# A change to a kernel

A Trainium2 kernel in raw Bass. Each change is traced through the code before it is run; then its result is given, and at the end why.

## The inputs

The reference program's inputs, by name, type and shape:

~~~text
x: float32 [8, 64, 512]
ctx_2048: float32 [8, 1601, 512]
L0_xattn_ln_w: float32 [512]
L0_xattn_ln_b: float32 [512]
L0_xattn_wq: float32 [2048, 512]
L0_xattn_wq_scale: float32 []
L0_xattn_q_in_scale: float32 [512]
L0_xattn_wqx: float32 [2048, 512]
L0_xattn_wqx_scale: float32 []
L0_xattn_qx_in_scale: float32 [512]
L0_xattn_wk: float32 [1024, 512]
L0_xattn_wk_scale: float32 []
L0_xattn_k_in_scale: float32 [512]
L0_xattn_wv: float32 [1024, 512]
L0_xattn_wv_scale: float32 []
L0_xattn_v_in_scale: float32 [512]
L0_xattn_w_kv_x: float32 [2048, 512]
L0_xattn_qln_w: float32 [128]
L0_xattn_qln_b: float32 [128]
L0_xattn_kln_w: float32 [128]
L0_xattn_kln_b: float32 [128]
L0_xattn_qxln_w: float32 [128]
L0_xattn_qxln_b: float32 [128]
L0_xattn_kxln_w: float32 [128]
L0_xattn_kxln_b: float32 [128]
L0_xattn_wproj: float32 [512, 4096]
L0_xattn_proj_w_scale: float32 []
L0_xattn_proj_in_scale: float32 []
L0_xattn_proj_smooth: float32 [4096]
L0_attn_gamma: float32 [512]
L0_attn_beta: float32 [512]
L0_attn_W1: float32 [128, 512]
L0_attn_b1: float32 [128]
L0_attn_W2: float32 [64, 128]
L0_attn_b2: float32 [64]
L0_attn_W3: float32 [1, 64]
L0_attn_b3: float32 [1]
L0_attn_Wqkv: float32 [192, 512]
L0_attn_bqkv: float32 [192]
L0_attn_Wout: float32 [512, 64]
L0_attn_bout: float32 [512]
L0_ffn_w1: float32 [2048, 512]
L0_ffn_b1: float32 [2048]
L0_ffn_w2: float32 [512, 2048]
L0_ffn_b2: float32 [512]
~~~

## The kernel

This version passes the check below. Parts that the changes do not touch are left out, as marked.

~~~python
from contextlib import ExitStack
import concourse.bass as bass
from concourse import mybir
P = 128
F32 = mybir.dt.float32
F32R = mybir.dt.float32r
BF16 = mybir.dt.bfloat16
FP8 = mybir.dt.float8e4
ALU = mybir.AluOpType
ACT = mybir.ActivationFunctionType
AX = mybir.AxisListType
EPS = 1e-5
SCALE = float(P) ** -0.5
ds = bass.ds
def cross_attention(nc, sems, ctx_t, ctx_n, q_dram, row_dram, wk_dram, wv_dram, rstd_dram, out_dram, ident_dram):
    B, SK, E = ctx_n.shape
    KP = ctx_t.shape[3]
    G = q_dram.shape[1]
    C = E // P
    NT = -(-SK // P)
    LAST = SK - (NT - 1) * P
    NG = -(-NT // 4)
    THIRD = KP // 3
    CH = [(0, 402), (402, 400), (802, 400), (1202, 400)]
    T0 = 3 * C
    PIECES = T0 + NT
    RING = 5
    assert KP % 6 == 0 and KP == CH[-1][0] + CH[-1][1] and PIECES % RING == 0 and G % 2 == 0
    NSTEP = B * G
    PE, DVE, ACT_, POOL, SP = nc.tensor, nc.vector, nc.scalar, nc.gpsimd, nc.sync
    with ExitStack() as stack:
        def sb(name, shape, dt=F32):
            return stack.enter_context(nc.sbuf_tensor(name, shape, dt))
        def ps(name, shape):
            return stack.enter_context(nc.psum_tensor(name, shape, F32))
        def sem(name):
            return sems.enter_context(nc.semaphore(name))
# ... lines 38 to 108 left out
        def wait(eng, s, value):
            if not (isinstance(value, int) and value <= 0):
                eng.wait_ge(s, value)
                if not isinstance(value, int) and eng in (SP, POOL):
                    eng.sem_inc(s_carry[eng], 1)
        def hi_engine(k):
            return ACT_
        def lo_engine(k):
            return DVE
        def upto(engine_of, eng, k):
            return sum(engine_of(i) is eng for i in range(k + 1))
        def wait_split(eng, b, k):
            for who, s in s_lo.items():
                wait(eng, s, b * upto(lo_engine, who, PIECES - 1) + upto(lo_engine, who, k))
        def load_piece(b, k):
            bb, kk = (b, k - RING) if k >= RING else (b - 1, k - RING + PIECES)
            who = lo_engine(kk)
            wait(SP, s_lo[who], bb * upto(lo_engine, who, PIECES - 1) + upto(lo_engine, who, kk))
            if k < T0:
                third, c = divmod(k, C)
                src, dst = ctx_t[b, c, :, third * THIRD:(third + 1) * THIRD], stage[:, k % RING, :]
            else:
                t = k - T0
                rows = P if t < NT - 1 else LAST
                src, dst = ctx_n[b, t * P:t * P + rows, :], stage[0:rows, k % RING, 0:E]
            SP.dma_start(dst, src).then_inc(s_stage[k % RING], 16)
        def load_wk(n, g):
            wait(SP, s_wk, n)
            SP.dma_start(wk_raw[:], wk_dram[:, g, :, :]).then_inc(s_wkin, 16)
        def load_wv(n, g):
            wait(SP, s_wv, n)
            SP.dma_start(wv_raw[:], wv_dram[:, :, g * P:(g + 1) * P]).then_inc(s_wvin, 16)
        def load_q(n, b, g):
            wait(SP, s_q, n - 1)
            wait(SP, s_bias, n - 1)
            SP.dma_start(q_raw[:, g % 2, 0:P], q_dram[b, g, :, :]).then_inc(s_qin[g % 2], 16)
            SP.dma_start(q_raw[:, g % 2, P:P + 1], row_dram[b, g, :].rearrange("(r a) -> r a", a=1)).then_inc(s_qin[g % 2], 16)
# ... lines 146 to 167 left out
        def split_wk(n, g):
            wait(POOL, s_wkin, 16 * (n + 1))
            wait(POOL, s_kx, 4 * (n - 1))
            POOL.tensor_scalar(wk_hi[:, g % 2, :, :], wk_raw[:], 1.0, None, ALU.mult).then_inc(s_wkh, 1)
            wait(POOL, s_wkh, n + 1)
            POOL.tensor_tensor(wk_lo[:, g % 2, :, :], wk_raw[:], wk_hi[:, g % 2, :, :].bitcast(F32),
                               ALU.subtract).then_inc(s_wk, 1)
        def split_wv(n):
            wait(POOL, s_wvin, 16 * (n + 1))
            wait(POOL, s_o, n)
            POOL.tensor_copy(wv_hi[:], wv_raw[:]).then_inc(s_wvh, 1)
            wait(POOL, s_wvh, n + 1)
            POOL.tensor_tensor(wv_lo[:], wv_raw[:], wv_hi[:].bitcast(F32), ALU.subtract).then_inc(s_wv, 1)
        def split_q(n, b, g):
            nth = b * (G // 2) + g // 2 + 1
            wait(POOL, s_qin[g % 2], 32 * nth)
            wait(POOL, s_sc, 4 * n)
            q = q_raw[:, g % 2, 0:P]
            POOL.tensor_copy(q_hi[:], q).then_inc(s_qh, 1)
            wait(POOL, s_qh, n + 1)
            POOL.tensor_tensor(q_lo[:], q, q_hi[:].bitcast(F32), ALU.subtract).then_inc(s_q, 1)
# ... lines 189 to 218 left out
        def c_par(j):
            return j % 2
        def key_squares(n, j):
# ... lines 222 to 226 left out
            PE.matmul(ssq_ps[:, 0:w], ones_r[:], sq_lo[:, c_par(j), 0:w],
                      start=False, stop=True).then_inc(s_ssq, 1)
            wait(ACT_, s_ssq, c + 1)
            if j == 0:
# ... lines 231 to 233 left out
        def key_rstd(n, b, g):
            wait(ACT_, s_ssqe, 4 * (n + 1))
            wait(ACT_, s_var, n)
            ACT_.dma_start(ssq_col[:], ssq_row[0:1, :]).then_inc(s_col, 16)
            wait(POOL, s_col, 16 * (n + 1))
            wait(POOL, s_pow, n)
            POOL.tensor_scalar(var_col[:], ssq_col[:], EPS, None, ALU.add).then_inc(s_var, 1)
            wait(POOL, s_var, n + 1)
            wait(POOL, s_rst, 16 * n)
            POOL.tensor_tensor(rstd_col[:], var_col[:], minus_half[:], ALU.pow).then_inc(s_pow, 1)
            wait(POOL, s_pow, n + 1)
            POOL.dma_start(rstd_dram[b, g, :].rearrange("(p t) -> p t", p=P), rstd_col[:]).then_inc(s_rst, 16)
        def spread_rstd(n, b, g):
            wait(SP, s_rst, 16 * (n + 1))
            wait(SP, s_ttr, 4 * n)
            SP.dma_start(rstd_bc[:], rstd_dram[b, g, 0:KP].partition_broadcast(P)).then_inc(s_bc, 16)
        def scores(n, g, j):
# ... lines 251 to 258 left out
            PE.matmul(out, q_hi[:], kx_lo[:, g % 2, c0:c0 + w], start=False, stop=False)
            PE.matmul(out, q_lo[:], kx_hi[:, g % 2, c0:c0 + w], start=False, stop=True).then_inc(s_sc, 1)
            v = min(w, SK - c0)
            if j == 0:
# ... lines 263 to 266 left out
            DVE.tensor_tensor_reduce(prob[:, c0:c0 + v], sc_ps[:, c_par(j), 0:v], rstd_bc[:, c0:c0 + v],
                                     1.0, -3.0e38, ALU.mult, ALU.max, chunk_max[:, j:j + 1]).then_inc(s_ttr, 1)
        def softmax_bias(n, g):
            row_term = q_raw[:, g % 2, P:P + 1]
            wait(DVE, s_ttr, 4 * (n + 1))
            wait(DVE, s_q, n + 1)
            DVE.tensor_reduce(row_max[:], chunk_max[:], AX.X, ALU.max).then_inc(s_max, 1)
            wait(DVE, s_max, n + 1)
            DVE.tensor_scalar(neg_bias[:], row_max[:], row_term, -SCALE, ALU.add, ALU.mult).then_inc(s_neg, 1)
            wait(DVE, s_neg, n + 1)
            wait(DVE, s_exp, n)
            DVE.scalar_tensor_tensor(exp_bias[:], row_term, SCALE, neg_bias[:], ALU.mult,
                                     ALU.add).then_inc(s_bias, 1)
        def exponentials(n):
            wait(ACT_, s_bias, n + 1)
            wait(ACT_, s_inv, n)
            ACT_.activation(prob[:, 0:SK], prob[:, 0:SK], ACT.Exp, bias=exp_bias[:, 0:1], scale=SCALE,
                            accum_out=row_sum[:]).then_inc(s_exp, 1)
        def tiles(t):
            return range(4 * t, min(4 * t + 4, NT))
# ... lines 287 to 320 left out
        def value_norm(n):
            wait(DVE, s_exp, n + 1)
            wait(DVE, s_ue, n)
            DVE.reciprocal(inv_sum[:], row_sum[:]).then_inc(s_inv, 1)
            wait(ACT_, s_inv, n + 1)
            wait(ACT_, s_u, NG * (n + 1))
            wait(ACT_, s_utr, n)
            ACT_.activation(u_sb[:], u_ps[:], ACT.Copy, scale=inv_sum[:, 0:1]).then_inc(s_ue, 1)
        def value_t(n):
            wait(PE, s_ue, n + 1)
            wait(PE, s_ptl, NG * n + 3)
            for i in range(C):
                mm = PE.transpose(t_ps[:, 0, i * P:(i + 1) * P], u_sb[:, i * P:(i + 1) * P], ident[:])
            mm.then_inc(s_utr, 1)
            src = t_ps[:, 0, :].rearrange("p (i r) -> p i r", i=C)
            wait(ACT_, s_utr, n + 1)
            wait(ACT_, s_o, n)
            ACT_.activation(ut_hi[:], src, ACT.Copy).then_inc(s_uth, 1)
            wait(DVE, s_uth, n + 1)
            DVE.tensor_tensor(ut_lo[:], src, ut_hi[:].bitcast(F32), ALU.subtract).then_inc(s_utl, 1)
        def output(n, b, g):
            wait(PE, s_utl, n + 1)
            wait(PE, s_wv, n + 1)
            wait(PE, s_ptl, NG * n + 4)
            for i in range(C):
                for m, (lhs, rhs) in enumerate(((wv_hi, ut_hi), (wv_hi, ut_lo), (wv_lo, ut_hi))):
                    mm = PE.matmul(t_ps[:, 1, 0:P], lhs[:, i, :], rhs[:, i, :],
                                   start=(i == 0 and m == 0), stop=(i == C - 1 and m == 2))
            mm.then_inc(s_o, 1)
            wait(DVE, s_o, n + 1)
            wait(DVE, s_out[g % 2], 16 * (b * (G // 2) + g // 2))
            DVE.tensor_copy(o_sb[:, g % 2, :], t_ps[:, 1, 0:P]).then_inc(s_oe, 1)
            wait(SP, s_oe, n + 1)
            S = P // 2
            dst = out_dram[16 + 2 * g:18 + 2 * g, :, :].rearrange("h d s -> d h s")[:, :, ds(b * S, S)]
            SP.dma_start(dst, o_sb[:, g % 2, :].rearrange("d (h s) -> d h s", h=2)).then_inc(s_out[g % 2], 16)
        def step(b, g, first=0, last=3):
# ... lines 358 to 374 left out
            left = list(left)
            def refill(place):
                for _ in range(min(at.get(place, 0), len(left))):
                    kk = left.pop(0)
                    split_piece(whose, kk)
                    if kk + RING < PIECES:
                        load_piece(whose, kk + RING)
# ... lines 382 to 474 left out
class Line:
    def __init__(self, nc, stack, n_dma=32):
        self.of = {e: stack.enter_context(nc.semaphore(f"line_{n}")) for n, e in
                   (("pe", nc.tensor), ("dve", nc.vector), ("act", nc.scalar), ("pool", nc.gpsimd))}
        self.count = {e: 0 for e in self.of}
        self.dma_sems = [stack.enter_context(nc.semaphore(f"line_dma{i}")) for i in range(n_dma)]
        self.dma_count = [0] * n_dma
        self.n_dma = 0
        self.met = {}
    def did(self, eng, ins):
        self.count[eng] += 1
        ins.then_inc(self.of[eng], 1)
        return self.of[eng], self.count[eng]
    def need(self, eng, *marks):
        for mark in marks:
            if mark is None:
                continue
            s, v = mark
            if self.met.get((eng, s), 0) < v:
                eng.wait_ge(s, v)
                self.met[eng, s] = v
    def dma(self, queue, out, in_, *marks):
        i = self.n_dma % len(self.dma_sems)
        self.n_dma += 1
        s = self.dma_sems[i]
        self.need(queue, *marks)
        if self.dma_count[i]:
            self.need(queue, (s, 16 * self.dma_count[i]))
        self.dma_count[i] += 1
        queue.dma_start(out, in_).then_inc(s, 16)
        return s, 16 * self.dma_count[i]
    def drain(self, *queues):
        for q in queues:
            for s, n in zip(self.dma_sems, self.dma_count):
                if n:
                    self.need(q, (s, 16 * n))
COLS = {}
N_COLS = 0
# ... lines 513 to 518 left out
ROWS = {}
N_ROWS = 0
# ... lines 521 to 524 left out
class Tokens:
    def __init__(self, nc, line, stack, dram, tag):
        self.nc, self.line, self.dram = nc, line, dram
        sb = lambda name, shape, dt=F32: stack.enter_context(nc.sbuf_tensor(f"{name}_{tag}", shape, dt))
        self.cols = sb("cols", [P, N_COLS])
        self.rows = sb("rows", [P, N_ROWS])
        self.ident = sb("ident", [P, P])
        self.const = [line.dma(nc.sync, self.cols[:], dram["cols"]),
                      line.dma(nc.sync, self.rows[:], dram["rows"][0, :].partition_broadcast(P)),
                      line.dma(nc.sync, self.ident[:], dram["ident"])]
        self.minus_half = sb("minus_half_t", [P, 4])
        line.need(nc.gpsimd, line.did(nc.gpsimd, nc.gpsimd.memset(self.minus_half[:], -0.5)))
    def col(self, name, i=0):
        a = COLS[name][0] + i
        return self.cols[:, a:a + 1]
    def row(self, name):
        a, b = ROWS[name]
        return self.rows[:, a:b]
    def layernorm(self, pool, src, dst, mark):
        nc, line = self.nc, self.line
        stats, mv, ve, rstd = pool
        V, G = nc.vector, nc.gpsimd
        line.need(V, mark)
        for t in range(4):
            m = line.did(V, V.bn_stats(stats[:, t, :], src[:, t, :]))
            line.need(V, m)
            m = line.did(V, V.bn_aggr(mv[:, t, :], stats[:, t, :]))
        line.need(G, m)
        m = line.did(G, G.tensor_scalar(ve[:], mv[:, :, 1], EPS, None, ALU.add))
        line.need(G, m)
        m = line.did(G, G.tensor_tensor(rstd[:], ve[:], self.minus_half[:], ALU.pow))
        line.need(V, m)
        for t in range(4):
            m = line.did(V, V.tensor_scalar(dst[:, t, :], src[:, t, :], mv[:, t, 0:1], rstd[:, t:t + 1],
                                            ALU.subtract, ALU.mult))
        return m
    def norm_pool(self, stack, tag):
        sb = lambda name, shape: stack.enter_context(self.nc.sbuf_tensor(f"{name}_{tag}", shape, F32))
        return sb("stats", [P, 4, 6]), sb("mv", [P, 4, 2]), sb("ve", [P, 4]), sb("rstd", [P, 4])
    def to_features(self, src, dst, banks, mark, scale=None, shift=None):
        nc, line = self.nc, self.line
        line.need(nc.tensor, mark, *self.const)
        line.need(nc.scalar, *self.const)
        free = [None] * len(banks)
        for c in range(4):
            bank = banks[c % len(banks)]
            line.need(nc.tensor, free[c % len(banks)])
            for t in range(4):
                ins = nc.tensor.transpose(bank[:, t * P:(t + 1) * P], src[:, t, c * P:(c + 1) * P], self.ident[:])
            m = line.did(nc.tensor, ins)
            line.need(nc.scalar, m)
            if scale is None:
                ins = nc.scalar.activation(dst[:, c, :], bank[:], ACT.Copy)
            else:
                ins = nc.scalar.activation(dst[:, c, :], bank[:], ACT.Identity,
                                           scale=self.col(scale, c), bias=self.col(shift, c))
            m = free[c % len(banks)] = line.did(nc.scalar, ins)
        return m
    def quantize_steps(self, tmp, src, recip, dst, dst_free, *marks):
        nc, line = self.nc, self.line
        V, A = nc.vector, nc.scalar
# ... lines 586 to 605 left out
    def quant_tmp(self, stack, tag):
        sb = lambda name, dt: stack.enter_context(self.nc.sbuf_tensor(f"{name}_{tag}", [P, 4, 512], dt))
        return (sb("t1", F32), sb("t2", BF16), sb("c2", BF16), sb("a8", FP8), sb("h8", FP8), sb("g8", FP8),
                sb("d", BF16))
def project_tokens(nc, line, tk):
    dram = tk.dram
    PE, V, A, G, SP = nc.tensor, nc.vector, nc.scalar, nc.gpsimd, nc.sync
    need, did, dma = line.need, line.did, line.dma
    with ExitStack() as stack:
        sb = lambda name, shape, dt=F32: stack.enter_context(nc.sbuf_tensor(name, shape, dt))
        ps = lambda name, shape: stack.enter_context(nc.psum_tensor(name, shape, F32))
# ... lines 617 to 626 left out
        with ExitStack() as inner:
            x_sb = inner.enter_context(nc.sbuf_tensor("x_a", [P, 4, 512], F32))
            x1 = inner.enter_context(nc.sbuf_tensor("x1_a", [P, 4, 512], F32))
# ... lines 630 to 660 left out
        landed = {}
        def load_block(n):
            w, _, _, _, i = blocks[n]
            landed[n] = dma(SP, w_raw[:, n % 2, :, :],
                            dram[w].rearrange("(c p) o -> p c o", p=P)[:, :, 512 * i:512 * i + 512], used_raw[n % 2])
# ... lines 666 to 671 left out
        row_free, rows_stored = [None] * 2, []
        quant_of, xq_free, split, at = {}, [None, None], {}, {}
        prev_qx, stored, row_terms = [], [], []
        def quantize(n):
            w, sc, head, kind, blk = blocks[n]
            if sc in quant_of:
                return
            slot = len(quant_of) % 2
            quant_of[sc] = None
            for m in tk.quantize_steps(tmp, lnT, recip[:, 4 * sc:4 * sc + 4], xq[:, slot, :, :], xq_free[slot]):
                quant_of[sc] = (slot, m)
                yield m
        def weights_high(n, c):
            r, sc = n % 2, blocks[n][1]
            need(A, landed[n], used_w[r])
            split[n, c] = did(A, A.activation(w_hi[:, r, c, :], w_raw[:, r, c, :], ACT.Copy,
                                              scale=w_sc[:, 4 * sc + c:4 * sc + c + 1]))
        def weights_low(n, c):
            r, sc = n % 2, blocks[n][1]
            need(V, landed[n], used_w[r], split[n, c])
            split[n] = used_raw[r] = did(V, V.scalar_tensor_tensor(
                w_lo[:, r, c, :], w_raw[:, r, c, :], w_sc[:, 4 * sc + c:4 * sc + c + 1],
                w_hi[:, r, c, :].bitcast(F32), ALU.mult, ALU.subtract))
            if c == 3 and n + 2 < len(blocks):
                load_block(n + 2)
# ... lines 697 to 837 left out
        def scores(i):
            t, gh = units[i]
            u, bank = i % 2, mm_ps[:, i % 2, :]
            need(PE, mm_free[u])
            for gi in range(4):
                g = 4 * gh + gi
                for b2 in range(2):
                    tok = slice(t * P + b2 * 64, t * P + b2 * 64 + 64)
                    ins = PE.matmul(bank[:, (2 * gi + b2) * 64:(2 * gi + b2 + 1) * 64], qT[:, g, 2 * t + b2, :],
                                    kT[:, g, tok], start=True, stop=True)
            s_ready[i] = did(PE, ins)
        def less_maximum(i):
            u = i % 2
            s3 = mm_ps[:, u, :].rearrange("p (k j) -> p k j", j=64)
            need(V, s_ready[i], p_free[u])
            need(V, did(V, V.tensor_reduce(mx[:, u, :], s3, AX.X, ALU.max)))
            mm_free[u] = did(V, V.tensor_tensor(prob[:, u, :].rearrange("p (k j) -> p k j", j=64), s3,
                                                mx[:, u, :].unsqueeze(2).broadcast_to([P, 8, 64]), ALU.subtract))
        def exponentials(i):
            u = i % 2
            need(A, mm_free[u])
            p_ready[i] = did(A, A.activation(prob[:, u, :], prob[:, u, :], ACT.Exp, scale=SCALE))
        def normalise_sum(i):
            u = i % 2
            p3 = prob[:, u, :].rearrange("p (k j) -> p k j", j=64)
            need(V, p_ready[i])
            need(V, did(V, V.tensor_reduce(sm[:, u, :], p3, AX.X, ALU.add)))
            need(V, did(V, V.reciprocal(inv[:, u, :], sm[:, u, :])))
            p_ready[i] = did(V, V.tensor_tensor(p3, p3, inv[:, u, :].unsqueeze(2).broadcast_to([P, 8, 64]), ALU.mult))
# ... lines 867 to 907 left out
def project_out(nc, line, tk, x2):
    dram = tk.dram
    PE, V, A, G, SP = nc.tensor, nc.vector, nc.scalar, nc.gpsimd, nc.sync
    need, did, dma = line.need, line.did, line.dma
    with ExitStack() as stack:
        sb = lambda name, shape, dt=F32: stack.enter_context(nc.sbuf_tensor(name, shape, dt))
        acc = stack.enter_context(nc.psum_tensor("acc_ps", [P, 4, 512], F32))
# ... lines 915 to 927 left out
        free, raw_in, w_in, steps = [None] * 2, {}, {}, {}
        def load_heads(n, *marks):
            raw_in[n] = dma(SP, raw[:, n % 2, :, :],
                            dram["cat"][4 * n:4 * n + 4, :, :].rearrange("f d s -> d f s"), *marks)
        def load_weights(n, *marks):
            w_in[n] = dma(SP, w_raw[:, n % 2, :, :],
                          dram["wprojT"][512 * n:512 * n + 512, :].rearrange("(f d) o -> d f o", d=P), *marks)
        def start(n):
            r = n % 2
            steps[n] = tk.quantize_steps(tmp[r], raw[:, r, :, :], recip[:, 4 * n:4 * n + 4], catq[:, r, :, :],
                                         free[r], raw_in[n], m_r)
            m = next(steps[n])
            if n + 2 < 8:
                load_heads(n + 2, m)
# ... lines 942 to 965 left out
        for t in range(4):
            m = did(V, V.scalar_tensor_tensor(x2[:, t, :], acc[:, t, :], psc[:, 0:1], x_sb[:, t, :], ALU.mult, ALU.add))
        line.drain(SP)
        return m
def sparse_attention(nc, line, tk, x2, x3, w1_place, landed, mark):
    dram = tk.dram
    PE, V, A, G, SP = nc.tensor, nc.vector, nc.scalar, nc.gpsimd, nc.sync
    need, did, dma = line.need, line.did, line.dma
    BIG = 3.0e38
    TOPK = 6
    with ExitStack() as stack:
        sb = lambda name, shape, dt=F32: stack.enter_context(nc.sbuf_tensor(name, shape, dt))
        ps = lambda name, shape: stack.enter_context(nc.psum_tensor(name, shape, F32))
        s_ps = ps("s_ps_d", [P, 4, 512])
        b_ps = ps("b_ps_d", [P, 2, 512])
        sim_ps = ps("sim_ps_d", [P, 512])
        v_ps = ps("v_ps_d", [P, 512])
        xln = sb("xln_d", [P, 4, 512])
        y = sb("y_d", [P, 4, 512])
# ... lines 985 to 990 left out
        wout = sb("wout_d", [64, 512])
        w3b = sb("w3b_d", [P, 2])
        blockmask = sb("blockmask", [P, 32])
        halfmask = sb("halfmask", [P, 4])
# ... lines 995 to 1002 left out
        qkv = dram["wqkvT"].rearrange("(c p) o -> p c o", p=P)
        loads = [dma(SP, w1[:], dram["w1aT"].rearrange("(c p) o -> p c o", p=P)),
                 *(dma(SP, wq2[:, :, h, :], qkv[:, :, 0:64]) for h in range(2)),
                 *(dma(SP, wk2[:, :, h, :], qkv[:, :, 64:128]) for h in range(2)),
                 dma(SP, wv[:], qkv[:, :, 128:192]), dma(SP, w2[:], dram["w2aT"]), dma(SP, wout[:], dram["woutT"]),
                 dma(SP, blockmask[:], dram["blockmask"]), dma(SP, halfmask[:], dram["halfmask"]),
                 dma(SP, offdiag[:], dram["offdiag"])]
        sums, thr, ones = sb("sums_d", [P, 5]), sb("thr_d", [P, 2]), sb("ones_d", [P, P])
        need(PE, did(G, G.memset(ones[:], 1.0)))
        m_sums = abs_sums(nc, line, w1_place[0], landed, yT[:].rearrange("p c s -> p (c s)"), sums)
        m = tk.layernorm(pool, x2, xln, mark)
        need(G, m)
        m = tk.layernorm(pool, xln, y, m)
        m = tk.to_features(y, yT, [b_ps[:, 0, :], b_ps[:, 1, :]], m, "gamma", "beta")
        for e in (PE, V, G):
            need(e, m, *loads)
        m_thr = ternary_threshold(nc, line, sums, ones, sim_ps[:, 0:1], thr, m_sums)
        for c in range(4):
            ins = PE.matmul(s_ps[:, 0, :], w1[:, c, :], yT[:, c, :], start=(c == 0), stop=(c == 3))
# ... lines 1022 to 1030 left out
        with ExitStack() as inner:
            vx_in = inner.enter_context(nc.sbuf_tensor("y2_d", [P, 4, 8, 2, 64], F32))
# ... lines 1033 to 1035 left out
            for b in range(8):
                for c in range(4):
                    ins = PE.matmul(v_ps[:, b * 64:(b + 1) * 64], vx_in[:, c, b, :, :].rearrange("p h s -> p (h s)"),
                                    wv[:, c, :], start=(c == 0), stop=(c == 3))
            m_v = did(PE, ins)
# ... lines 1041 to 1043 left out
        did(A, A.activation(hT[:], s_ps[:, 0, :], ACT.Copy))
        m_h = did(A, A.activation(hTb[:], s_ps[:, 0, :], ACT.Identity, bias=tk.col("b1")))
        m_z = did(G, G.memset(qbd[:], 0.0))
        m_w3 = did(G, G.memset(w3b[:], 0.0))
        need(A, m_z, m_q, m_k, m_w3)
        for b2 in range(2):
            hr = slice(64 * b2, 64 * b2 + 64)
            did(A, A.activation(qbd[hr, :, b2, :], s_ps[hr, 1, :].rearrange("p (k h s) -> p k h s", h=2, s=64)[:, :, b2, :],
                                ACT.Identity, bias=tk.col("bq")[hr, :]))
            did(A, A.activation(k2[hr, :, :], s_ps[hr, 2, :].rearrange("p (k h s) -> p k h s", h=2, s=64)[:, :, b2, :],
                                ACT.Identity, bias=tk.col("bk")[hr, :]))
            m_qk = did(A, A.activation(w3b[hr, b2:b2 + 1], tk.col("w3")[hr, :], ACT.Copy))
        need(V, m_v)
        need(V, did(V, V.tensor_tensor(v2[:], v_ps[:].rearrange("p (b e) -> p b e", b=8),
                                       tk.row("bv").unsqueeze(1).broadcast_to([P, 8, 64]), ALU.add)))
        m_vb = did(V, V.tensor_tensor(vblk[:].rearrange("p b (k x) -> p (b k) x", x=4),
                                      v2[:].rearrange("p b (k x) -> p (b k) x", x=4),
                                      halfmask[:].unsqueeze(1).broadcast_to([P, P, 4]), ALU.mult))
        sim2 = sb("sim2", [P, 4, 72])
        with ExitStack() as inner:
            isb = lambda name, shape: inner.enter_context(nc.sbuf_tensor(name, shape, F32))
            pair1 = isb("pair1", [P, 4, 64, 64])
            pair2 = isb("pair2", [P, 2, 64, 64])
            simx = isb("simx", [64, 512])
            below = yT[:].rearrange("p c s -> p (c s)")
            m_w1 = m_y2
            p1_free, p2_free, b_free = [None] * 4, [None] * 2, [None] * 2
            need(V, m_h)
            need(G, m_h)
            need(PE, m_qk)
            for k in range(4):
                m_r = [None] * 2
                for b2 in range(2):
                    b, r = 2 * k + b2, (2 * k + b2) % 4
                    eng = V if b2 == 0 else G
                    need(eng, p1_free[r])
                    hb, hh = hTb[:, b * 64:(b + 1) * 64], hT[:, b * 64:(b + 1) * 64]
                    m = did(eng, eng.tensor_tensor(pair1[:, r, :, :], hb.unsqueeze(2).broadcast_to([P, 64, 64]),
                                                   hh.unsqueeze(1).broadcast_to([P, 64, 64]), ALU.subtract))
                    need(A, m)
                    m_r[b2] = did(A, A.activation(pair1[:, r, :, :], pair1[:, r, :, :], ACT.Relu))
                need(PE, *m_r)
                need(V, p2_free[k % 2])
                m_w1 = ternary_quarter(nc, line, w1_place, k, below[:], thr, m_thr, m_w1)
                for ch in range(8):
                    need(PE, b_free[ch % 2])
                    for b2 in range(2):
                        r = (2 * k + b2) % 4
                        ins = PE.matmul(b_ps[64 * b2:64 * b2 + 64, ch % 2, :], w2[:],
                                        pair1[:, r, 8 * ch:8 * ch + 8, :].rearrange("p i j -> p (i j)"),
                                        start=True, stop=True)
                    m = did(PE, ins)
                    need(V, m)
                    m = b_free[ch % 2] = did(V, V.tensor_scalar(
                        pair2[:, k % 2, 8 * ch:8 * ch + 8, :].rearrange("p i j -> p (i j)"), b_ps[:, ch % 2, :],
                        tk.col("b2"), 0.0, ALU.add, ALU.max))
                p1_free[(2 * k) % 4] = p1_free[(2 * k + 1) % 4] = (line.of[PE], line.count[PE])
                need(PE, m)
                for j in range(64):
                    ins = PE.matmul(sim_ps[0:64, k * P:(k + 1) * P].rearrange("p (b j) -> p j b", b=2)[:, j, :],
                                    pair2[:, k % 2, :, j], w3b[:], start=True, stop=True)
                m_sim = p2_free[k % 2] = did(PE, ins)
            need(V, m_sim)
            m_s = did(V, V.tensor_scalar(simx[:], sim_ps[0:64, :], tk.row("b3")[0:64, :], None, ALU.add))
            m_i = did(G, G.memset(sim2[:], -BIG))
            moved = [dma(SP, sim2[64 * b2:64 * b2 + 64, :, 0:64],
                         simx[:].rearrange("p (k b j) -> p k b j", k=4, b=2)[:, :, b2, :], m_s, m_i)
                     for b2 in range(2)]
            for e in (PE, V, A, G):
                need(e, *moved)
        picked = sb("picked", [P, 4, 72])
        mask = sb("mask", [P, 4, 64])
        top = sb("top", [P, 4, 8])
        need(V, did(V, V.tensor_tensor(sim2[:, :, 0:64], sim2[:, :, 0:64],
                                       offdiag[:].unsqueeze(1).broadcast_to([P, 4, 64]), ALU.mult)))
        for k in range(4):
            m = did(V, V.max(top[:, k, :], sim2[:, k, 0:64]))
        need(V, m)
        need(V, did(V, V.memset(top[:, :, TOPK:8], -BIG)))
        for k in range(4):
            m = did(V, V.match_replace(picked[:, k, :], top[:, k, :], sim2[:, k, :], BIG))
        need(V, m)
        m_mask = did(V, V.tensor_scalar(mask[:], picked[:, :, 0:64], BIG, -1.0e30, ALU.not_equal, ALU.mult))
        need(V, m_mask)
        kblk = sb("kblk", [P, 2, 32, 64])
# ... lines 1129 to 1135 left out
        aoT = sb("aoT_d", [64, 512])
        need(G, m_qk)
        need(V, m_qk)
        kb_free, pr_free, pr_ready = [None] * 2, [None] * 2, [None] * 2
        ao_free, s_free, sc_free, pt_free, b_free = None, None, None, None, [None] * 2
        def weigh(k):
            nonlocal s_free, sc_free
# ... lines 1143 to 1147 left out
            for i in range(4):
                ins = PE.matmul(s_ps[:, i, :], qbd[:, k, :, :].rearrange("p b s -> p (b s)"),
                                kblk[:, r, 8 * i:8 * i + 8, :].rearrange("p h s -> p (h s)"), start=True, stop=True)
            m = kb_free[r] = did(PE, ins)
            need(V, m, sc_free)
            s3 = s_ps[:].rearrange("p i (h j) -> p (i h) j", j=64)
            m = s_free = did(V, V.scalar_tensor_tensor(sc[:], s3, 2.0 ** -0.5,
                                                       mask[:, k, :].unsqueeze(1).broadcast_to([P, 32, 64]),
                                                       ALU.mult, ALU.add))
            need(V, m)
            need(V, did(V, V.tensor_reduce(mx[:], sc[:], AX.X, ALU.max)))
            need(V, pr_free[r])
            m = did(V, V.tensor_tensor(prob[:, r, :, :], sc[:], mx[:].unsqueeze(2).broadcast_to([P, 32, 64]),
                                       ALU.subtract))
            sc_free = m
        def exponentials(k):
            r = k % 2
            need(A, sc_free)
            pr_ready[r] = did(A, A.activation(prob[:, r, :, :], prob[:, r, :, :], ACT.Exp))
        def mix(k):
            nonlocal ao_free, pt_free
            r = k % 2
            need(V, pr_ready[r], ao_free)
            m_s = did(V, V.tensor_reduce(sm[:], prob[:, r, :, :], AX.X, ALU.add))
            need(V, m_s)
            need(V, did(V, V.reciprocal(inv[:], sm[:])))
            need(PE, pr_ready[r])
            for i in range(4):
                need(PE, b_free[i % 2])
                for hp in range(4):
                    ins = PE.transpose(b_ps[:, i % 2, hp * P:(hp + 1) * P],
                                       prob[:, r, 8 * i + 2 * hp:8 * i + 2 * hp + 2, :].rearrange("p h j -> p (h j)"),
                                       tk.ident[:])
                m = did(PE, ins)
                need(A, m, pt_free)
                b_free[i % 2] = m_p = did(A, A.activation(probT[:, i, :], b_ps[:, i % 2, :], ACT.Copy))
            pr_free[r] = m
            need(V, m)
            need(PE, m_p, ao_free)
            for hp in range(16):
                ins = PE.matmul(v_ps[:, hp * 8:hp * 8 + 8],
                                probT[:, hp // 4, (hp % 4) * P:(hp % 4 + 1) * P],
                                vblk[:, 2 * k:2 * k + 2, 4 * hp:4 * hp + 4], start=True, stop=True)
            m = pt_free = did(PE, ins)
            need(V, m)
            for b2 in range(2):
                hr = slice(64 * b2, 64 * b2 + 64)
                src = v_ps[hr, 0:P].rearrange("p (q b x) -> p q b x", q=16, b=2)[:, :, b2, :]
                ao_free = did(V, V.tensor_tensor(
                    ao[hr, k, :].rearrange("p (q h d) -> p q h d", h=2, d=2), src.rearrange("p q (h d) -> p q h d", d=2),
# ... lines 1198 to 1208 left out
        for k in range(4):
            ins = PE.transpose(sim_ps[0:64, k * P:(k + 1) * P], ao[:, k, :], tk.ident[:])
        m = did(PE, ins)
        need(A, m)
        m = did(A, A.activation(aoT[:], sim_ps[0:64, :], ACT.Copy))
        need(PE, m)
        for t in range(4):
            ins = PE.matmul(s_ps[:, t, :], aoT[:, t * P:(t + 1) * P], wout[:], start=True, stop=True)
        m = did(PE, ins)
        m1 = did(G, G.tensor_tensor(xln[:], xln[:], x2[:], ALU.add))
        need(G, m1)
        m1 = did(G, G.tensor_tensor(xln[:], xln[:], tk.row("bout").unsqueeze(1).broadcast_to([P, 4, 512]), ALU.add))
        need(V, m, m1)
        m = did(V, V.tensor_tensor(x3[:], s_ps[:], xln[:], ALU.add))
        line.drain(SP)
        return m, m_w1
def ternary_place(nc, stack, name, shape):
    with nc.sbuf_tensor(f"{name}_raw", shape, F32) as raw:
        pass
    w = stack.enter_context(nc.sbuf_tensor(name, shape, F32R))
    return raw, w
def load_ternary(line, queue, dram_w, raw, *marks):
    src = dram_w.rearrange("(c p) o -> p c o", p=P)
    n = src.shape[1] // 4
    return [line.dma(queue, raw[:, i * n:i * n + n, :], src[:, i * n:i * n + n, :], *marks)
            for i in range(4)]
def abs_sums(nc, line, raw, landed, junk, sums):
    A = nc.scalar
    flat = raw[:].rearrange("p c o -> p (c o)")
    for i in range(4):
        line.need(A, landed[i])
        m = line.did(A, A.activation(junk[:], flat[:, 2048 * i:2048 * i + 2048], ACT.Abs, accum_out=sums[:, i:i + 1]))
        line.need(A, m)
    return m
def ternary_threshold(nc, line, sums, ones, bank, thr, *marks):
    PE, V = nc.tensor, nc.vector
    need, did = line.need, line.did
    need(V, *marks)
    m = did(V, V.tensor_reduce(sums[:, 4:5], sums[:, 0:4], AX.X, ALU.add))
    need(PE, m)
    m = did(PE, PE.matmul(bank, ones[:], sums[:, 4:5], start=True, stop=True))
    need(V, m)
    need(V, did(V, V.tensor_scalar(thr[:, 0:1], bank, 1.0 / (512 * 2048), 0.7, ALU.mult, ALU.mult)))
    return did(V, V.tensor_scalar(thr[:, 1:2], thr[:, 0:1], -1.0, None, ALU.mult))
def ternary_quarter(nc, line, place, i, below, thr, *marks):
    V, G = nc.vector, nc.gpsimd
    raw, part = (x[:].rearrange("p c o -> p (c o)")[:, 2048 * i:2048 * i + 2048] for x in place)
    line.need(G, *marks)
    line.need(V, *marks)
    m = line.did(G, G.tensor_scalar(below[:], raw, thr[:, 1:2], None, ALU.is_le))
    line.need(V, m)
    return line.did(V, V.scalar_tensor_tensor(part, raw, thr[:, 0:1], below[:], ALU.is_ge, ALU.subtract))
def ternary_ffn(nc, line, tk, x3, w1t, m_w1, mark):
    dram = tk.dram
    PE, V, A, G, SP = nc.tensor, nc.vector, nc.scalar, nc.gpsimd, nc.sync
    need, did, dma = line.need, line.did, line.dma
    RING = 3
    with ExitStack() as stack:
        sb = lambda name, shape, dt=F32: stack.enter_context(nc.sbuf_tensor(name, shape, dt))
        ps = lambda name, shape: stack.enter_context(nc.psum_tensor(name, shape, F32))
        h_ps = ps("h_ps_e", [P, RING, 512])
        o_ps = ps("o_ps_e", [P, 4, 512])
        m_ps = ps("m_ps_e", [P, 512])
        place = ternary_place(nc, stack, "w2t", [P, 16, 512])
        w2t = place[1]
        below = sb("below_e", [P, 2, 2048])
        junk = sb("junk_e", [P, 2048])
        ones = sb("ones_e", [P, P])
        sums = sb("sums_e", [P, 5])
        thr = sb("thr_e", [P, 2])
        xn = sb("xn_e", [P, 4, 512])
        xT = sb("xT_e", [P, 4, 512])
        x_hi = sb("xhi_e", [P, 4, 512], F32R)
        x_lo = sb("xlo_e", [P, 4, 512], F32R)
        h = sb("h_e", [P, RING, 512])
        h_hi = sb("hhi_e", [P, RING, 512], F32R)
        h_lo = sb("hlo_e", [P, RING, 512], F32R)
        pool = tk.norm_pool(stack, "e")
        landed = load_ternary(line, SP, dram["ffn_w2T"], place[0])
        m_1 = did(G, G.memset(ones[:], 1.0))
        m = tk.layernorm(pool, x3, xn, mark)
        m_sums = abs_sums(nc, line, place[0], landed, junk, sums)
        m = tk.to_features(xn, xT, [h_ps[:, 0, :], h_ps[:, 1, :]], m)
        need(V, m)
        need(PE, m)
        m = did(V, V.tensor_copy(x_hi[:], xT[:]))
        need(V, m)
        m_x = did(V, V.tensor_tensor(x_lo[:], xT[:], x_hi[:].bitcast(F32), ALU.subtract))
        need(PE, m_1)
        m_thr = ternary_threshold(nc, line, sums, ones, m_ps[:, 0:1], thr, m_sums)
        need(PE, m_w1, m_x)
        hs_ready, hs_free, hp_free, w_ready, w_below = {}, [None] * RING, [None] * RING, {}, {}
        def hidden(f):
            r = f % RING
            need(PE, hs_free[r])
            for c in range(4):
                for part in (x_hi, x_lo):
                    ins = PE.matmul(h_ps[:, r, :], w1t[:, c, f * P:(f + 1) * P], part[:, c, :],
                                    start=(c == 0 and part is x_hi), stop=(c == 3 and part is x_lo))
            m = did(PE, ins)
            need(A, m, hs_free[r])
            m = did(A, A.activation(h[:, r, :], h_ps[:, r, :], ACT.Gelu, bias=tk.col("ffn_b1", f)))
            need(V, m, hp_free[r])
            m = did(V, V.tensor_copy(h_hi[:, r, :], h[:, r, :]))
            need(V, m)
            hs_ready[f] = hs_free[r] = did(V, V.tensor_tensor(h_lo[:, r, :], h[:, r, :], h_hi[:, r, :].bitcast(F32),
                                                              ALU.subtract))
        def output(f):
            r = f % RING
            need(PE, hs_ready[f], w_ready[f // 4])
            for t in range(4):
                for part in (h_hi, h_lo):
                    ins = PE.matmul(o_ps[:, t, :], part[:, r, t * P:(t + 1) * P], w2t[:, f, :],
                                    start=(f == 0 and part is h_hi), stop=(f == 15 and part is h_lo))
            hp_free[r] = did(PE, ins)
        hidden(0)
        w_ready[0] = ternary_quarter(nc, line, place, 0, below[:, 0, :], thr, m_thr)
        hidden(1)
        for f in range(16):
            if f % 4 == 0 and f < 12:
                q = f // 4 + 1
                w_ready[q] = ternary_quarter(nc, line, place, q, below[:, q % 2, :], thr, w_ready.get(q - 2))
            if f + 2 < 16:
                hidden(f + 2)
            output(f)
        need(G, m_x)
        m1 = did(G, G.tensor_tensor(xn[:], x3[:], tk.row("ffn_b2").unsqueeze(1).broadcast_to([P, 4, 512]), ALU.add))
        need(V, hp_free[15 % RING], m1)
        for t in range(4):
            m = did(V, V.tensor_tensor(xT[:, t, :], o_ps[:, t, :], xn[:, t, :], ALU.add))
            dma(SP, dram["out"][t * P:(t + 1) * P, :], xT[:, t, :], m)
        line.drain(SP)
def build(nc, dram):
    with ExitStack() as stack:
        line = Line(nc, stack)
        with ExitStack() as keep:
            tk = Tokens(nc, line, keep, dram, "early")
# ... lines 1346 to 1350 left out
        with ExitStack() as keep:
            tk = Tokens(nc, line, keep, dram, "late")
            for e in (nc.tensor, nc.vector, nc.scalar, nc.gpsimd):
                line.need(e, *tk.const)
            x2 = keep.enter_context(nc.sbuf_tensor("x2", [P, 4, 512], F32))
            x3 = keep.enter_context(nc.sbuf_tensor("x3", [P, 4, 512], F32))
            w1_place = ternary_place(nc, keep, "w1t", [P, 4, 2048])
            landed = load_ternary(line, nc.scalar, dram["ffn_w1T"], w1_place[0])
            m = project_out(nc, line, tk, x2)
            nc.all_engine_barrier()
            m, m_w1 = sparse_attention(nc, line, tk, x2, x3, w1_place, landed, m)
            nc.all_engine_barrier()
            ternary_ffn(nc, line, tk, x3, w1_place[1], m_w1, m)
def kernel(**inputs):
# ... lines 1365 to 1368 left out
    X, T = "L0_xattn_", "L0_attn_"
    def column(v):
        return v.reshape(-1, P).T
# ... lines 1372 to 1381 left out
    row_parts = {
        "bout": a[T + "bout"], "ffn_b2": a["L0_ffn_b2"], "bv": a[T + "bqkv"][128:192], "b3": a[T + "b3"],
        **{n: a[X + n] for n in ("wq_scale", "wqx_scale", "wk_scale", "wv_scale", "proj_w_scale", "proj_in_scale")},
    }
    ctx = a["ctx_2048"]
    B, SK, E = ctx.shape
    KP = 1602
# ... lines 1389 to 1408 left out
    dram, ins = {}, {}
    for name, v in arrays.items():
        v = ins[f"in_{name}"] = np.ascontiguousarray(v)
        dram[name] = nc.dram_tensor(f"in_{name}", v.shape, F32, kind="ExternalInput").ap()
    for name, shape in (("q_cross", (B, 8, P, P)), ("row_cross", (B, 8, P)), ("wk_c", (P, 8, 4, P)),
                        ("rstd", (B, 8, 13 * P)), ("cat", (32, P, 512))):
        dram[name] = nc.dram_tensor(f"scratch_{name}", shape, F32, kind="Internal").ap()
    dram["out"] = nc.dram_tensor("out_dram", (B * 64, E), F32, kind="ExternalOutput").ap()
# ... lines 1417 to 1420 left out
~~~

## The check

Each version is built for the chip and then run in the instruction-level simulator with its race detector on. The run must end, and the outputs must be finite and agree with the reference within bounds. A version can fail by a data race, a semaphore race, a deadlock, NaN or inf, wrong values, a read of memory that it has not written, or a refusal by the build. The simulator fills memory that was never written with NaN and refuses most reads of bytes that still belong to an earlier tile.

## Change 1, to the kernel above

~~~diff
--- before.py
+++ after.py
@@ -1060,17 +1060,35 @@
                                       v2[:].rearrange("p b (k x) -> p (b k) x", x=4),
                                       halfmask[:].unsqueeze(1).broadcast_to([P, P, 4]), ALU.mult))
         sim2 = sb("sim2", [P, 4, 72])
+        m_i = did(G, G.memset(sim2[:], -BIG))
+        moved = []
         with ExitStack() as inner:
             isb = lambda name, shape: inner.enter_context(nc.sbuf_tensor(name, shape, F32))
             pair1 = isb("pair1", [P, 4, 64, 64])
-            pair2 = isb("pair2", [P, 2, 64, 64])
-            simx = isb("simx", [64, 512])
+            pair2 = isb("pair2", [P, 4, 512])
+            simx = isb("simx", [2, 2, 1024])
             below = yT[:].rearrange("p c s -> p (c s)")
             m_w1 = m_y2
-            p1_free, p2_free, b_free = [None] * 4, [None] * 2, [None] * 2
+            p1_free, p2_free, b_free, row_free = [None] * 4, [None] * 4, [None] * 2, [None] * 2
+            p2_ready, sx_free = {}, [(), ()]
             need(V, m_h)
             need(G, m_h)
-            need(PE, m_qk)
+            need(PE, m_qk, m_vb)
+            def last_layer(m):
+                k, ch = divmod(m, 8)
+                bank = (sim_ps, v_ps)[m % 2]
+                need(PE, p2_ready[m], row_free[m % 2])
+                mark = p2_free[m % 4] = did(PE, PE.matmul(bank[0:2, :], w3b[:], pair2[:, m % 4, :], start=True, stop=True))
+                r, h = m // 2 % 2, m % 2
+                need(A, mark, *(sx_free[r] if h == 0 else ()))
+                mark = row_free[m % 2] = did(A, A.activation(simx[:, r, 512 * h:512 * h + 512], bank[0:2, :],
+                                                             ACT.Identity, bias=tk.row("b3")[0:2, :]))
+                if h == 1:
+                    i0 = 8 * (ch - 1)
+                    sx_free[r] = [dma(SP, sim2[64 * b2 + i0:64 * b2 + i0 + 16, k, 0:64],
+                                      simx[b2:b2 + 1, r, :].rearrange("o (i j) -> o i j", j=64), mark, m_i)
+                                  for b2 in range(2)]
+                    moved.extend(sx_free[r])
             for k in range(4):
                 m_r = [None] * 2
                 for b2 in range(2):
@@ -1083,9 +1101,9 @@
                     need(A, m)
                     m_r[b2] = did(A, A.activation(pair1[:, r, :, :], pair1[:, r, :, :], ACT.Relu))
                 need(PE, *m_r)
-                need(V, p2_free[k % 2])
                 m_w1 = ternary_quarter(nc, line, w1_place, k, below[:], thr, m_thr, m_w1)
                 for ch in range(8):
+                    item = 8 * k + ch
                     need(PE, b_free[ch % 2])
                     for b2 in range(2):
                         r = (2 * k + b2) % 4
@@ -1093,22 +1111,13 @@
                                         pair1[:, r, 8 * ch:8 * ch + 8, :].rearrange("p i j -> p (i j)"),
                                         start=True, stop=True)
                     m = did(PE, ins)
-                    need(V, m)
-                    m = b_free[ch % 2] = did(V, V.tensor_scalar(
-                        pair2[:, k % 2, 8 * ch:8 * ch + 8, :].rearrange("p i j -> p (i j)"), b_ps[:, ch % 2, :],
-                        tk.col("b2"), 0.0, ALU.add, ALU.max))
-                p1_free[(2 * k) % 4] = p1_free[(2 * k + 1) % 4] = (line.of[PE], line.count[PE])
-                need(PE, m)
-                for j in range(64):
-                    ins = PE.matmul(sim_ps[0:64, k * P:(k + 1) * P].rearrange("p (b j) -> p j b", b=2)[:, j, :],
-                                    pair2[:, k % 2, :, j], w3b[:], start=True, stop=True)
-                m_sim = p2_free[k % 2] = did(PE, ins)
-            need(V, m_sim)
-            m_s = did(V, V.tensor_scalar(simx[:], sim_ps[0:64, :], tk.row("b3")[0:64, :], None, ALU.add))
-            m_i = did(G, G.memset(sim2[:], -BIG))
-            moved = [dma(SP, sim2[64 * b2:64 * b2 + 64, :, 0:64],
-                         simx[:].rearrange("p (k b j) -> p k b j", k=4, b=2)[:, :, b2, :], m_s, m_i)
-                     for b2 in range(2)]
+                    need(V, m, p2_free[item % 4])
+                    p2_ready[item] = b_free[ch % 2] = did(V, V.tensor_scalar(
+                        pair2[:, item % 4, :], b_ps[:, ch % 2, :], tk.col("b2"), 0.0, ALU.add, ALU.max))
+                    if item >= 1:
+                        last_layer(item - 1)
+                p1_free[(2 * k) % 4] = p1_free[(2 * k + 1) % 4] = m
+            last_layer(31)
             for e in (PE, V, A, G):
                 need(e, *moved)
         picked = sb("picked", [P, 4, 72])
@@ -1250,8 +1259,8 @@
     need(V, m)
     need(V, did(V, V.tensor_scalar(thr[:, 0:1], bank, 1.0 / (512 * 2048), 0.7, ALU.mult, ALU.mult)))
     return did(V, V.tensor_scalar(thr[:, 1:2], thr[:, 0:1], -1.0, None, ALU.mult))
-def ternary_quarter(nc, line, place, i, below, thr, *marks):
-    V, G = nc.vector, nc.gpsimd
+def ternary_quarter(nc, line, place, i, below, thr, *marks, on=None):
+    V, G = nc.vector, on or nc.gpsimd
     raw, part = (x[:].rearrange("p c o -> p (c o)")[:, 2048 * i:2048 * i + 2048] for x in place)
     line.need(G, *marks)
     line.need(V, *marks)
@@ -1287,13 +1296,13 @@
         landed = load_ternary(line, SP, dram["ffn_w2T"], place[0])
         m_1 = did(G, G.memset(ones[:], 1.0))
         m = tk.layernorm(pool, x3, xn, mark)
-        m_sums = abs_sums(nc, line, place[0], landed, junk, sums)
         m = tk.to_features(xn, xT, [h_ps[:, 0, :], h_ps[:, 1, :]], m)
         need(V, m)
         need(PE, m)
         m = did(V, V.tensor_copy(x_hi[:], xT[:]))
         need(V, m)
         m_x = did(V, V.tensor_tensor(x_lo[:], xT[:], x_hi[:].bitcast(F32), ALU.subtract))
+        m_sums = abs_sums(nc, line, place[0], landed, junk, sums)
         need(PE, m_1)
         m_thr = ternary_threshold(nc, line, sums, ones, m_ps[:, 0:1], thr, m_sums)
         need(PE, m_w1, m_x)
@@ -1321,8 +1330,8 @@
                     ins = PE.matmul(o_ps[:, t, :], part[:, r, t * P:(t + 1) * P], w2t[:, f, :],
                                     start=(f == 0 and part is h_hi), stop=(f == 15 and part is h_lo))
             hp_free[r] = did(PE, ins)
+        w_ready[0] = ternary_quarter(nc, line, place, 0, below[:, 0, :], thr, m_thr, on=V)
         hidden(0)
-        w_ready[0] = ternary_quarter(nc, line, place, 0, below[:, 0, :], thr, m_thr)
         hidden(1)
         for f in range(16):
             if f % 4 == 0 and f < 12:
~~~

### Trace

1. Hunks in order.
 - Hunk 1: `m_i = did(G, G.memset(sim2[:], -BIG))` moves ahead of the pair loop; `pair2` becomes [P, 4, 512], `simx` [2, 2, 1024]; `last_layer` is added, using `sim_ps`, `v_ps`, `w3b`, `sim2` and DMAs on SP; PE also needs `m_vb`.
 - Hunk 2: the wait on `p2_free[k % 2]` per k goes and `item` appears.
 - Hunk 3: the 64 small matmuls, the V add of b3 and the two moves go; `p2_ready`, `p2_free[item % 4]` and `p1_free = m` replace them.
 - Hunk 4: `ternary_quarter` gets `on=None`.
 - Hunk 5: `abs_sums` in `ternary_ffn` moves below the `x_lo` split.
 - Hunk 6: quarter 0 runs with `on=V`, before `hidden(0)`.

2. Indices of `last_layer`. For m=0: k=0, ch=0, bank `sim_ps`, r=0, h=0, columns 0:512. For m=1: `v_ps`, r=0, h=1, columns 512:1024, i0=0, and 16 rows go to partitions 0..15 and 64..79. For m=17: k=2, ch=1, r=0, i0=0. For m=31: k=3, ch=7, r=1, i0=48, rows 48..63 and 112..127. Each chunk holds eight i by 64 j, so `simx[b2, r, :]` is 16 by 64 in i-major order. The removed code gave partition i, column (k, b, j); the values agree.

3. Operand legality. The output `bank[0:2, :]` is 512 fp32, one bank, with `w3b` [P, 2] stationary. ScalarE reads PSUM and writes SBUF; its bias is `tk.row("b3")[0:2, :]`, a broadcast row that the removed lines already used as a per-partition scalar. The DMA source is [1, 16, 64] against [16, 64]. Could that be refused? The kernel issues `ACT_.dma_start(ssq_col[:], ssq_row[0:1, :])`, whose column side is later stored as `"(p t) -> p t"` with p=P; sides of unlike shape but equal count are thus in use.

4. Slots of `pair2`. Item 4 reuses slot 0 and V waits for `p2_free[0]`, set by `last_layer(0)`, which was called in trip 1. Item 31 uses slot 3 and waits for `last_layer(27)`, called in trip 28. Every mark exists before its wait. `last_layer(item - 1)` waits for `p2_ready[item - 1]`, already issued on V. No cycle appears: PE follows V, A follows PE, SP follows A, and A waits only for DMAs of two groups before.

5. PSUM banks. `row_free[m % 2]` keeps PE off a bank until A has read it. The first use of `v_ps` follows `need(PE, ..., m_vb)`, after V's read of it. The first use of `sim_ps` follows `p2_ready[0]`, a V mark later than `ternary_threshold`'s read of the bank. After the loop every engine waits for `moved`, which follows the last A read.

6. `p1_free` now takes `m`. In the loop `m` is `did(PE, ins)` and is no longer overwritten by the V mark; `last_layer`'s parameter `m` is local. So it is the PE mark of the last reader of `pair1`, as required.

7. Early `memset(sim2)`. Whose bytes are they? `sim2` is allocated after the `with` holding `vx_in` ("y2_d", 16 KiB per partition) has closed. `ternary_place` shows that a closed tensor's bytes are handed to the next one, so `sim2` (1152 bytes) may lie on `vx_in`, which PE reads until `m_v`. V has `need(V, m_v)`; G's printed waits since `loads` do not include `m_v`, and `need(G, m_h)` comes after the new memset. Before, the memset came after the loop. Lines 1022 to 1030 and 1041 to 1043 are left out and could hold allocations or a G wait, so this is a possible race, not settled.

8. Moved `abs_sums` in the FFN. A waits for `landed[i]`; its sums go through `m_sums` to V in `ternary_threshold`. `junk` and `sums` have no other user between. The move closes.

9. Quarter 0 on V. `V, G = nc.vector, on or nc.gpsimd` makes both names V. V waits for `m_thr`, writes `below[:, 0, :]`, waits for its mark, then writes `part`. The overwritten `raw` was summed by A, and V had waited for `m_sums`. Quarter 0 itself is ordered.

10. What did the old call do besides? `line.need(G, *marks)` made GpSimd wait for `m_thr`. With G bound to V, that wait is gone from GpSimd. Which later line restores it? At f=0 the call is `ternary_quarter(nc, line, place, 1, below[:, 1, :], thr, w_ready.get(q - 2))` with q=1, so `w_ready.get(-1)` is None. `need` skips None, and nothing is waited for.

11. GpSimd's instructions in `ternary_ffn` before that call are `memset(ones)`, then layernorm's add and pow, which wait for the V mark of `bn_aggr`. That V count is below `m_thr`: V still has the normalisation, the `x_hi` and `x_lo` copies and the threshold to do. `hidden` adds no G instruction, and `need(G, m_x)` comes only after the loop.

12. So quarter 1's `G.tensor_scalar(below[:], raw, thr[:, 1:2], None, ALU.is_le)` starts after pow on GpSimd, while V writes `thr[:, 1:2]` with no order between them. G also reads `raw` columns 2048:4096, written by SP's `load_ternary`; the waits on `landed` are A's alone, and the path A to V to G went through `m_thr`. The Trainium skill's big-picture page says engines run in parallel and synchronise only through semaphores; Line emits none here. Quarter 2 does wait, for `w_ready[0]`, which is later than `m_thr` on V, but it comes after quarter 1.

13. Could that early read count first as unwritten or non-finite? `thr_e` is read ahead of its write on a likely schedule, and what earlier phases left there cannot be told from the printed lines. The unordered pair read/write on `thr` and on the second quarter of `raw` exists on every schedule.

14. Weighing. The certain fault is the lost GpSimd wait on `m_thr` before quarter 1, a race on `thr` and `raw`. The `sim2` memset over `vx_in` would be met earlier if the bytes overlap, and is the same class. A NaN or unwritten read is the second reading of the same fault. The forecast is a data race.

Verdict before the run: it fails with a data race (chance of passing: 4 in 100).

### Result

The version failed with a data race.

~~~text
RaceCondition: Single-core race (core 0)
READ(w2t_raw) without proper synchronization with prior op WRITE(w2t_raw) that updates line_dma21 to 64, but this READ only waited on line_dma21 >= 48. The prior op is SDMA packets on HWDGE queue of SP (qSPDynamicHW) engines 0,1,2,3,4,5,6,7,8,9,10,11,12,13,14,15 (#698 on engine 0).
Prior Instruction I-13718 :  SP DMACopy out=[dt.float32@w2t_raw_set+2048:[[8192, 128], [512, 4], [1, 512]]] in=[dt.float32@in_ffn_w2T_set+262144:[[512, 128], [65536, 4], [1, 512]]] queue=qSPDynamicHW mode=Copy oob_is_err=True cce_op=AluOpType.bypass single_packet=False ant_dge_precooked=True  update:S[line_dma21]+=16
Current Instruction I-13829 :  PL TensorScalarPtr out=[dt.float32@below_e_set+2048:[[4096, 128], [1, 2048]]] in=[dt.float32@w2t_raw_set+2048:[[8192, 128], [1, 2048]], dt.float32@thr_e_set+1:[[2, 128], [1, 1]]] op0=AluOpType.is_le reverse0=False op1=AluOpType.bypass reverse1=False apply_transpose=False is_tensor_scalar_addr=False is_scalar_tensor_tensor=False is_tensor_tensor_scan=False negate_second_output=False  update:S[line_pool]++1
~~~

## Trying a fix

Steps 10 to 12 found it. I-13829 is quarter 1's GpSimd compare: it reads `w2t_raw` from element 2048 and `thr_e` column 1. Its wait on line_dma21 reached 48, while I-13718 brings it to 64. Passing `m_thr` restores the path through A and V.

~~~diff
--- before.py
+++ after.py
@@ -1337,5 +1337,5 @@
             if f % 4 == 0 and f < 12:
                 q = f // 4 + 1
-                w_ready[q] = ternary_quarter(nc, line, place, q, below[:, q % 2, :], thr, w_ready.get(q - 2))
+                w_ready[q] = ternary_quarter(nc, line, place, q, below[:, q % 2, :], thr, m_thr, w_ready.get(q - 2))
             if f + 2 < 16:
                 hidden(f + 2)
~~~

GpSimd now waits for `m_thr`, which follows both `thr` writes on V and, through `m_sums`, all four waits on `landed`. V has already met the mark, so quarters 2 and 3 gain no new dependency and no cycle forms. Quarter 0 stays on V. The remaining risk is a hidden second fault, chiefly the early `sim2` memset over `vx_in`; the run reached a later phase without naming it, so a pass is likely. Chance of passing: 88 in 100.

The patched version passed the check.

The patched version passes, so the check confirms the lost wait and finds no second fault behind it; it was not run on a chip. The patch cures the fault and gives up nothing of the change: quarter 0 stays on V, and quarter 1's compare needs the threshold anyway. A `need(G, m_thr)` before the loop would serve equally. The hunks were not tested one by one.

## Why change 1 failed

The rule is that an order must reach the engine that reads: ScalarE's waits in `abs_sums` say nothing for GpSimd unless a chain of marks carries them there. Before the change, quarter 0's `line.need(G, *marks)` carried it. The Trainium skill's big-picture page says engines run in parallel and synchronise only through semaphores, so on a chip stale weights or a stale threshold could be read.

The trace in hindsight. The forecast was right, and steps 10 to 12 decided it. The message names only the `raw` pair; the `thr` pair follows from the printed code, and the repair orders both. Step 3 is inexact in one detail: the tensor stored as `"(p t) -> p t"` is `rstd_col`, computed from `ssq_col`. Its doubt about the DMA shapes is settled for the check, since the patched version passed with those lines. Step 7's possible race of the `sim2` memset with `vx_in` rested on left-out lines and on assumed placement; the patched version keeps that memset, and the check does not object to it.

To carry over. When a helper's work moves to another engine, list the waits it gave the old engine, and check that every later use on the old engine that relied on them, here quarter 1's call with its None mark, is still ordered after the loads and the threshold.
